# A change to a kernel

A Trainium2 kernel in Tile for eight cores. Each change is traced through the code before it is run; then its result is given, and at the end why.

## The inputs

From the reference program:

~~~python
kernel_name = 'mk_flamingo_gated_d1_seqx_r4_59b707'
~~~

The reference program's inputs, by name, type and shape, before any split over the cores:

~~~text
x: bfloat16 [4, 512, 256]
ctx_1024: bfloat16 [4, 512, 256]
g_xattn: bfloat16 [1]
g_ffn: bfloat16 [1]
L0_xattn_wq: bfloat16 [256, 256]
L0_xattn_bq: bfloat16 [256]
L0_xattn_wk: bfloat16 [256, 256]
L0_xattn_bk: bfloat16 [256]
L0_xattn_wv: bfloat16 [256, 256]
L0_xattn_bv: bfloat16 [256]
L0_ffn_Wq: bfloat16 [256, 256]
L0_ffn_Wk_c: bfloat16 [256, 64]
L0_ffn_Wv_c: bfloat16 [256, 64]
L0_ffn_Wk: bfloat16 [64, 256]
L0_ffn_Wv: bfloat16 [64, 256]
L0_ffn_Wo: bfloat16 [256, 256]
L0_ffn_W_shared_in: bfloat16 [256, 1024]
L0_ffn_W_shared_out: bfloat16 [512, 256]
L0_ffn_W1_shared: bfloat16 [256, 1024]
L0_ffn_W2_experts: bfloat16 [8, 512, 256]
L0_ffn_Wg_gate: bfloat16 [256, 2]
L0_ffn_We_gate: bfloat16 [256, 8]
L0_ffn_group_bias: bfloat16 [2]
L0_ffn_expert_bias: bfloat16 [8]
L0_ffn_norm1_w: bfloat16 [256]
L0_ffn_norm2_w: bfloat16 [256]
~~~

## The kernel

This version passes the check below.

~~~python
import numpy as np
import ml_dtypes
import concourse.bass as bass
import concourse.tile as tile
from concourse.masks import make_identity
from concourse import mybir
from concourse.libnrt import (
    PhysicalAddress,
    get_dma_mask_from_physical,
    logical_to_physical_core_id,
)
from concourse.kernels.custom_comms.operand import DstId, remote_transfer
F32 = mybir.dt.float32
F16 = mybir.dt.float16
BF = mybir.dt.bfloat16
AF = mybir.ActivationFunctionType
OP = mybir.AluOpType
AX = mybir.AxisListType
BATCH = ("core_a", "core_b")
def input_shard_spec():
    return {
        "x": (BATCH, "hbm", None),
        "ctx_1024": (BATCH, None, None),
    }
def _tables():
    ident = np.eye(128)
    mask = np.zeros((128, 8, 128), np.float32)
    for h in range(8):
        mask[h * 16:(h + 1) * 16, h, :] = 1
    p = np.arange(128) % 16
    inv = 1.0 / 10000.0 ** (np.arange(0, 16, 2, dtype=np.float32) / 16)
    ang = np.arange(512, dtype=np.float32)[None, :] * inv[p // 2][:, None].astype(np.float32)
    rope = np.stack([np.cos(ang), np.sin(ang)], 1).reshape(128, 2, 2, 256)
    rope = np.ascontiguousarray(rope.transpose(2, 0, 1, 3)).astype(np.float32)
    return ident, mask, rope
def _engines(mask, n, skip=0):
    es = [e for e in range(16) if mask >> e & 1 and not skip >> e & 1][:n]
    assert len(es) == n
    return sum(1 << e for e in es)
SHIFT2 = 24.0
SUM_MAX = 1e25
class Kern:
    def __init__(self, tc, ins, outs):
        self.tc, self.nc, self.ins, self.outs = tc, tc.nc, ins, outs
    def load(self):
        nc, ins, cp = self.nc, self.ins, self.cp
        _, mask, rope = _tables()
        t = lambda shape, dt, name: cp.tile(shape, dt, name=name)
        I = lambda k: ins["L0_xattn_" + k]
        Fn = lambda k: ins["L0_ffn_" + k]
        bc = lambda ap, n: ap[:].rearrange("(o n) -> o n", o=1).broadcast_to([128, n])
        rows = lambda ap: ap[:, :].rearrange("(c p) o -> p c o", p=128)
        self.x_bf = t([128, 2, 256], BF, "x_bf")
        nc.sync.dma_start(out=self.x_bf[:], in_=ins["x"][0].rearrange("(c p) d -> p c d", p=128))
        self.wnat = {k: t([128, 2, 256], BF, "n" + k) for k in ("wk", "wq", "wv")}
        nc.scalar.dma_start(out=self.wnat["wk"][:], in_=rows(I("wk")))
        self.ctx = t([128, 4, 256], BF, "ctx")
        nc.sync.dma_start(out=self.ctx[:], in_=ins["ctx_1024"][0].rearrange("(c p) d -> p c d", p=128))
        self.bias = t([128, 3, 256], BF, "bias")
        nc.sync.dma_start(out=self.wnat["wq"][:], in_=rows(I("wq")))
        nc.sync.dma_start(out=self.bias[:, 1, :], in_=bc(I("bk"), 256))
        nc.sync.dma_start(out=self.bias[:, 0, :], in_=bc(I("bq"), 256))
        self.mask = t([128, 8, 128], F16, "mask")
        nc.sync.dma_start(out=self.mask[:], in_=nc.inline_tensor(mask.astype(np.float16), name="hmask")[:])
        nc.sync.dma_start(out=self.wnat["wv"][:], in_=rows(I("wv")))
        nc.sync.dma_start(out=self.bias[:, 2, :], in_=bc(I("bv"), 256))
        self.warm = t([128, 1], F32, "warm")
        nc.vector.memset(self.warm[:], 0.0)
        nc.scalar.activation(self.warm[:], self.warm[:], AF.Exp)
        self.ident = t([128, 128], BF, "ident")
        make_identity(nc, self.ident[:])
        self.identh = t([128, 128], F16, "identh")
        nc.gpsimd.tensor_copy(self.identh[:], self.ident[:])
        self.eps = t([128, 1], F32, "eps")
        nc.vector.memset(self.eps[:], 1e-6)
        self.mhalf = t([128, 2], F32, "mhalf")
        nc.gpsimd.memset(self.mhalf[:], -0.5)
        self.avg = t([128, 1], BF, "avg")
        nc.vector.memset(self.avg[:], 1.0 / 128)
        self.idle = t([128, 512], BF, "idle")
        nc.vector.memset(self.idle[:], 0.0)
        self.keep_warm(6)
        self.one = t([128, 1], BF, "one")
        nc.vector.memset(self.one[:], 1.0)
        self.g = t([128, 2], BF, "g")
        self.tg = t([128, 2], F32, "tg")
    def load_late(self):
        nc, ins, cp = self.nc, self.ins, self.cp
        rope = _tables()[2]
        t = lambda shape, dt, name: cp.tile(shape, dt, name=name)
        Fn = lambda k: ins["L0_ffn_" + k]
        bc = lambda ap, n: ap[:].rearrange("(o n) -> o n", o=1).broadcast_to([128, n])
        rows = lambda ap: ap[:, :].rearrange("(c p) o -> p c o", p=128)
        self.Wc = t([128, 2, 128], BF, "Wc")
        nc.sync.dma_start(out=self.Wc[:, :, 0:64], in_=rows(Fn("Wk_c")))
        nc.sync.dma_start(out=self.Wc[:, :, 64:128], in_=rows(Fn("Wv_c")))
        self.Wkv = t([128, 256], BF, "Wkv")
        nc.sync.dma_start(out=self.Wkv[0:64, :], in_=Fn("Wk")[:, :])
        nc.sync.dma_start(out=self.Wkv[64:128, :], in_=Fn("Wv")[:, :])
        self.Wq = t([128, 2, 256], BF, "Wq")
        nc.sync.dma_start(out=self.Wq[:], in_=rows(Fn("Wq")))
        self.rope = t([128, 2, 256], F32, "rope")
        half = nc.sync.partition_id() % 2
        rt = nc.inline_tensor(rope, name="ropetab")
        nc.sync.dma_start(out=self.rope[:], in_=rt[bass.ds(half, 1)].rearrange("o p a t -> (o p) a t"))
        self.Wo = t([128, 2, 256], BF, "Wo")
        nc.sync.dma_start(out=self.Wo[:], in_=rows(Fn("Wo")))
        nc.gpsimd.dma_start(out=self.g[:, 0:1], in_=bc(ins["g_xattn"], 1))
        nc.gpsimd.dma_start(out=self.g[:, 1:2], in_=bc(ins["g_ffn"], 1))
        self.n1 = t([128, 256], BF, "n1")
        nc.gpsimd.dma_start(out=self.n1[:], in_=bc(Fn("norm1_w"), 256))
        self.n2 = t([128, 256], BF, "n2")
        nc.gpsimd.dma_start(out=self.n2[:], in_=bc(Fn("norm2_w"), 256))
        self.Wg = t([128, 2, 10], BF, "Wg")
        nc.gpsimd.dma_start(out=self.Wg[:, :, 0:2], in_=rows(Fn("Wg_gate")))
        nc.gpsimd.dma_start(out=self.Wg[:, :, 2:10], in_=rows(Fn("We_gate")))
        self.gb = t([128, 10], BF, "gb")
        nc.gpsimd.dma_start(out=self.gb[:, 0:2], in_=bc(Fn("group_bias"), 2))
        nc.gpsimd.dma_start(out=self.gb[:, 2:10], in_=bc(Fn("expert_bias"), 8))
        self.W1 = t([128, 2, 1024], BF, "W1")
        nc.sync.dma_start(out=self.W1[:], in_=rows(Fn("W1_shared")))
        self.Ws = t([128, 2, 1024], BF, "Ws")
        nc.sync.dma_start(out=self.Ws[:], in_=rows(Fn("W_shared_in")))
        self.Wso = t([128, 4, 256], BF, "Wso")
        nc.sync.dma_start(out=self.Wso[:], in_=rows(Fn("W_shared_out")))
        self.W2 = t([128, 8, 4, 256], BF, "W2")
        for j in range(4):
            nc.sync.dma_start(
                out=self.W2[:, 2 * j:2 * j + 2], in_=Fn("W2_experts")[2 * j:2 * j + 2].rearrange("e (c p) d -> p e c d", p=128))
    def evac(self, eng, dst, src, scale=1.0):
        nc = self.nc
        if eng == "act":
            nc.scalar.activation(dst, src, AF.Copy, scale=scale)
        elif scale == 1.0:
            nc.vector.tensor_copy(dst, src)
        else:
            nc.vector.tensor_scalar(dst, src, scale, None, op0=OP.mult)
    def wtile(self, shape, dt, name):
        return self.wp.tile(shape, dt, name=name, tag="w")
    def stile(self, shape, dt, name):
        return self.scp.tile(shape, dt, name=name, tag="s")
    def ftile(self, shape, dt, name):
        return self.fp.tile(shape, dt, name=name, tag="f")
    def otile(self, shape, dt, name):
        return self.op.tile(shape, dt, name=name, tag="o")
    def transpose2(self, dst, src, eng, ps=None):
        nc = self.nc
        if ps is None:
            ps = self.wtile([128, 2, 128], F16, "tps")
        for c in range(2):
            nc.tensor.transpose(ps[:, c, :], src[:, c * 128:(c + 1) * 128], self.identh[:])
        self.evac(eng, dst, ps[:])
    def qblocks(self, dst, qT, grp):
        src = qT.rearrange("p (o t) -> p o t", o=1).broadcast_to([128, 8, 128])
        self.nc.vector.tensor_tensor(dst[:, grp], src, self.mask[:], op=OP.mult)
    def keep_warm(self, n):
        ps = self.wtile([128, 512], F32, "warm_ps")
        for _ in range(n):
            self.nc.tensor.matmul(ps[:], lhsT=self.idle[:, 0:128], rhs=self.idle[:], start=True, stop=True)
    def S(self, i):
        nc = self.nc
        qblk, grp, kt, _, _, _, shift = self.steps[i]
        s = self.stile([128, 8, 128], F32, "s_ps")
        for a in range(2):
            nc.tensor.matmul(s[:, 4 * a:4 * a + 4, :], lhsT=kt(), rhs=qblk()[:, grp, 4 * a:4 * a + 4, :], start=True, stop=True)
        p = self.pp.tile([128, 8, 128], BF, name="p_sb")
        self.exp = nc.scalar.activation(p[:], s[:], AF.Exp, bias=-shift).ins
        self.probs[i] = p
    def P(self, i):
        nc = self.nc
        _, grp, _, v, o_ps, first, _ = self.steps[i]
        p = self.probs.pop(i)
        for h in range(8):
            nc.tensor.matmul(o_ps()[:, grp * 8 + h, :], lhsT=p[:, h, :], rhs=v()[:, grp * 8 + h, :],
                             start=first and h == 0, stop=True, skip_group_check=True)
    def normalized(self, o, o_ps, grp, slot):
        nc = self.nc
        rc = self.rcs[:, slot, grp * 8:grp * 8 + 8].rearrange("p (h o) -> p h o", o=1)
        nc.vector.reciprocal(rc, o_ps[:, grp * 8:grp * 8 + 8, 16:17])
        nc.vector.tensor_tensor(o.rearrange("p (h e) -> p h e", h=8), o_ps[:, grp * 8:grp * 8 + 8, 0:16],
                                rc.broadcast_to([128, 8, 16]), op=OP.mult)
    def start(self):
        tc, nc = self.tc, self.nc
        t = lambda shape, dt, name: self.cp.tile(shape, dt, name=name)
        self.rcs = t([128, 4, 16], F32, "rcs")
        st = t([128, 2, 6], F32, "bst")
        mv = t([128, 2, 2], F32, "bmv")
        rs = t([128, 2], F32, "brs")
        for qt in range(2):
            nc.vector.bn_stats(st[:, qt, :], self.x_bf[:, qt, :])
        for qt in range(2):
            nc.vector.bn_aggr(mv[:, qt, :], st[:, qt, :])
        nc.vector.tensor_scalar(rs[:], mv[:, :, 1], 1e-5, None, op0=OP.add)
        self.pow0 = nc.gpsimd.tensor_tensor(rs[:], rs[:], self.mhalf[:], op=OP.pow).ins
        wT = {}
        wT["wk"] = self.wtrans("wk", self.wtile, "act")
        ctxT = t([128, 2, 512], BF, "ctxT")
        cps = []
        for ic in range(2):
            cps.append(self.stile([128, 512], BF, "cps"))
            for c in range(4):
                nc.tensor.transpose(cps[ic][:, c * 128:(c + 1) * 128], self.ctx[:, c, ic * 128:(ic + 1) * 128], self.ident[:])
        self.evac("act", ctxT[:, 0, :], cps[0][:])
        wT["wq"] = self.wtrans("wq", self.wtile, "act")
        xn = t([128, 2, 256], F16, "xn")
        xnT = t([128, 2, 256], F16, "xnT")
        xps = self.otile([128, 2, 2, 128], F16, "xps")
        for qt in range(2):
            nc.vector.tensor_scalar(xn[:, qt, :], self.x_bf[:, qt, :], mv[:, qt, 0:1], rs[:, qt:qt + 1],
                                    op0=OP.subtract, op1=OP.mult)
            for c in range(2):
                nc.tensor.transpose(xps[:, c, qt, :], xn[:, qt, c * 128:(c + 1) * 128], self.identh[:])
        nc.vector.tensor_copy(ctxT[:, 1, :], cps[1][:])
        nc.vector.tensor_copy(xnT[:], xps[:].rearrange("p c q t -> p c (q t)"))
        bps = self.otile([128, 4], F32, "bps")
        bcol = t([128, 4], F32, "bcol")
        for j in range(4):
            nc.tensor.matmul(bps[:, j:j + 1], lhsT=self.bias[:, j // 2, (j % 2) * 128:(j % 2 + 1) * 128], rhs=self.avg[:],
                             start=True, stop=True, skip_group_check=True)
        nc.vector.tensor_copy(bcol[:], bps[:])
        kT = [t([128, 512], F16, "kT%d" % g) for g in range(2)]
        qT = [t([128, 256], F16, "qT%d" % g) for g in range(2)]
        self.qblk = [[t([128, 2, 8, 128], F16, "qblk%d%d" % (a, i)) for i in range(2)] for a in range(2)]
        self.kT1 = kT
        self.v1 = [t([128, 16, 17], BF, "v%d" % c) for c in range(4)]
        for c in range(4):
            nc.gpsimd.memset(self.v1[c][:, :, 16:17], 1.0)
        for qt in range(2):
            nc.gpsimd.memset(self.vv[qt][0][:, :, 16:17], 1.0)
        def kq(grp):
            gs = slice(grp * 128, (grp + 1) * 128)
            ps = self.wtile([128, 512], F32, "pk")
            for ic in range(2):
                nc.tensor.matmul(ps[:], lhsT=wT["wk"][:, ic, gs], rhs=ctxT[:, ic, :], start=(ic == 0), stop=(ic == 1))
            nc.scalar.activation(kT[grp][:], ps[:], AF.Identity, bias=bcol[:, 2 + grp:3 + grp])
            ps = self.wtile([128, 256], F32, "pq")
            for ic in range(2):
                nc.tensor.matmul(ps[:], lhsT=wT["wq"][:, ic, gs], rhs=xnT[:, ic, :], start=(ic == 0), stop=(ic == 1))
            nc.vector.tensor_scalar(qT[grp][:], ps[:], bcol[:, grp:grp + 1], 0.25, op0=OP.add, op1=OP.mult)
            self.qblocks(self.qblk[0][0], qT[grp][:, 0:128], grp)
        def values(c):
            ps = self.wtile([128, 256], F32, "pv")
            for ic in range(2):
                nc.tensor.matmul(ps[:], lhsT=ctxT[:, ic, c * 128:(c + 1) * 128], rhs=wT["wv"][:, ic, :],
                                 start=(ic == 0), stop=(ic == 1))
            nc.vector.tensor_tensor(self.v1[c][:, :, 0:16], ps[:].rearrange("p (h e) -> p h e", h=16),
                                    self.bias[:, 2, :].rearrange("p (h e) -> p h e", h=16), op=OP.add)
        kq(0)
        kq(1)
        wT["wv"] = self.wtrans("wv", self.otile, "act")
        self.S(0)
        self.S(1)
        values(0)
        values(1)
        values(2)
        self.S(2)
        self.P(0)
        values(3)
        self.S(3)
        self.P(1)
        for grp in range(2):
            self.qblocks(self.qblk[0][1], qT[grp][:, 128:256], grp)
    def wtrans(self, k, pool, eng):
        nc = self.nc
        ps = pool([128, 2, 256], BF, "wps")
        for oc in range(2):
            for ic in range(2):
                nc.tensor.transpose(ps[:, ic, oc * 128:(oc + 1) * 128],
                                    self.wnat[k][:, oc, ic * 128:(ic + 1) * 128], self.ident[:])
        w = self.cp.tile([128, 2, 256], BF, name="T" + k)
        self.evac(eng, w[:], ps[:])
        return w
    def compose(self):
        nc = self.nc
        with self.tc.issue_after(self.exp):
            nc.scalar.activation(self.tg[:], self.g[:], AF.Tanh)
        t = lambda shape, dt, name: self.cp.tile(shape, dt, name=name)
        pair = lambda ap: ap.rearrange("p (a two) -> p a two", two=2)
        ps = self.wtile([128, 2, 128], BF, "pwc")
        for ic in range(2):
            nc.tensor.transpose(ps[:, ic, :], self.Wc[:, ic, :], self.ident[:])
        WcT = t([128, 2, 128], BF, "WcT")
        nc.vector.tensor_copy(WcT[:], ps[:])
        yield
        self.Wkr = t([128, 2, 2, 256], F16, "Wkr")
        self.Wvf = t([128, 2, 256], F16, "Wvf")
        for ic in range(2):
            ps = self.wtile([128, 256], F32, "pwk")
            nc.tensor.matmul(ps[:], lhsT=WcT[0:64, ic, :], rhs=self.Wkv[0:64, :], start=True, stop=True)
            nc.vector.tensor_copy(self.Wkr[:, ic, 0, :], ps[:])
            d, s = pair(self.Wkr[:, ic, 1, :]), pair(self.Wkr[:, ic, 0, :])
            nc.gpsimd.tensor_scalar(d[:, :, 0], s[:, :, 1], -1.0, None, op0=OP.mult)
            nc.gpsimd.tensor_copy(d[:, :, 1], s[:, :, 0])
            ps = self.wtile([128, 256], F32, "pwv")
            nc.tensor.matmul(ps[:], lhsT=WcT[64:128, ic, :], rhs=self.Wkv[64:128, :], start=True, stop=True)
            nc.vector.tensor_copy(self.Wvf[:, ic, :], ps[:])
            yield
        self.Wqr = t([128, 2, 2, 256], BF, "Wqr")
        with self.tc.issue_after(self.pow0):
            for ic in range(2):
                nc.gpsimd.tensor_scalar(self.Wqr[:, ic, 0, :], self.Wq[:, ic, :], 0.25, None, op0=OP.mult)
                d, s = pair(self.Wqr[:, ic, 1, :]), pair(self.Wqr[:, ic, 0, :])
                nc.gpsimd.tensor_scalar(d[:, :, 0], s[:, :, 1], -1.0, None, op0=OP.mult)
                nc.gpsimd.tensor_copy(d[:, :, 1], s[:, :, 0])
            self.n2g = t([128, 256], F32, "n2g")
            nc.gpsimd.tensor_scalar(self.n2g[:], self.n2[:], self.tg[:, 1:2], None, op0=OP.mult)
    def middle(self, qt, exchange=True):
        nc, sp = self.nc, self.sp
        ev = "act" if qt else "dve"
        x1 = self.x1[qt]
        st = sp.tile([128, 2, 6], F32, name="cst")
        o = sp.tile([128, 256], F32, name="o_sb")
        for grp in range(2):
            gs = slice(grp * 128, (grp + 1) * 128)
            self.normalized(o[:, gs], self.o1[qt], grp, qt)
            nc.vector.scalar_tensor_tensor(x1[:, gs], o[:, gs], self.tg[:, 0:1], self.x_bf[:, qt, gs], op0=OP.mult, op1=OP.add)
            nc.vector.bn_stats(st[:, grp, :], x1[:, gs])
            if grp == 0:
                yield
        mv = sp.tile([128, 2], F32, name="cmv")
        nc.vector.bn_aggr(mv[:], st[:])
        rs = sp.tile([128, 1], F32, name="crs")
        nc.vector.tensor_scalar(rs[:], mv[:, 1:2], 1e-5, None, op0=OP.add)
        nc.gpsimd.tensor_tensor(rs[:], rs[:], self.mhalf[:, 0:1], op=OP.pow)
        srch = sp.tile([128, 256], F16, name="srch")
        nc.vector.tensor_scalar(srch[:], x1[:], mv[:, 0:1], rs[:], op0=OP.subtract, op1=OP.mult)
        yield
        srcT = sp.tile([128, 2, 128], F16, name="srcT")
        self.transpose2(srcT[:], srch[:], ev)
        yield
        rt = self.rope[:, :, qt * 128:(qt + 1) * 128].rearrange("p (o a) t -> p o a t", o=1).broadcast_to([128, 2, 2, 128])
        kown, vown = self.kk[qt][0], self.vv[qt][0]
        self.rotated(kown[:], self.Wkr, srcT, rt)
        ps = self.wtile([128, 256], F32, "pv2")
        for ic in range(2):
            nc.tensor.matmul(ps[:], lhsT=srcT[:, ic, :], rhs=self.Wvf[:, ic, :], start=(ic == 0), stop=(ic == 1))
        self.evac(ev, vown[:, :, 0:16], ps[:].rearrange("p (h e) -> p h e", h=16))
        if exchange:
            self.send([qt], self.cc.sems[qt])
        yield
        q2T = sp.tile([128, 2, 128], F16, name="q2T")
        self.rotated(q2T[:], self.Wqr, srcT, rt)
        for grp in range(2):
            self.qblocks(self.qblk[1][qt], q2T[:, grp, :], grp)
        nc.gpsimd.tensor_scalar(self.src[qt][:], x1[:], mv[:, 0:1], rs[:], op0=OP.subtract, op1=OP.mult)
    def rotated(self, dst, w, srcT, rt):
        nc = self.nc
        ps = self.wtile([128, 2, 2, 128], F32, "prot")
        for grp in range(2):
            for a in range(2):
                for ic in range(2):
                    nc.tensor.matmul(ps[:, grp, a, :], lhsT=w[:, ic, a, grp * 128:(grp + 1) * 128], rhs=srcT[:, ic, :],
                                     start=(ic == 0), stop=(ic == 1), skip_group_check=True)
        m = self.sp.tile([128, 2, 2, 128], F16, name="rot")
        nc.vector.tensor_tensor(m[:], ps[:], rt, op=OP.mult)
        nc.vector.tensor_tensor(dst, m[:, :, 0, :], m[:, :, 1, :], op=OP.add)
    def arms(self):
        for arm in self.tc.SwitchCoreId([mybir.EngineType.Pool], n=256):
            par = arm.node_id_4 & 1
            phys = [logical_to_physical_core_id(arm.logical - arm.logical % 8 + r, par, trn_type="TRN2") for r in range(8)]
            yield arm, phys, arm.logical % 8
    def send(self, qts, sem):
        cc = self.cc
        for arm, phys, me in self.arms():
            pa = PhysicalAddress.from_phys(phys[me ^ 1])
            mask = get_dma_mask_from_physical(phys[me], phys[me ^ 1])
            to = [DstId(rid=arm.pa.rid, pnc=pa.pnc)]
            m1 = _engines(mask, 8)
            m2 = _engines(mask, 8, m1)
            for qt in qts:
                (kown, koth), (vown, voth) = self.kk[qt], self.vv[qt]
                cc.remote_dma_fused([
                    remote_transfer(dst_ids=to, dma_engine_mask=m1, remote_sem=sem.sem, src=kown[:], dst=koth[:]),
                    remote_transfer(dst_ids=to, dma_engine_mask=m2, remote_sem=sem.sem, src=vown[:], dst=voth[:]),
                ])
        cc.wait_inc(sem, 16 * len(qts), acquire=[a for qt in qts for a in (self.kk[qt][1][:], self.vv[qt][1][:])])
    def rms_scale(self, u, name, eng):
        nc, sp = self.nc, self.sp
        junk = sp.tile([128, 256], BF, name="junk")
        ss = sp.tile([128, 1], F32, name="ss" + name)
        if eng == "act":
            nc.scalar.activation(junk[:], u, AF.Square, scale=1.0 / 16, accum_out=ss[:])
        else:
            nc.vector.scalar_tensor_tensor(junk[:], u, 1.0 / 256, u, op0=OP.mult, op1=OP.mult, accum_out=ss[:])
        rs = sp.tile([128, 1], F32, name="rr" + name)
        nc.vector.tensor_scalar(rs[:], ss[:], 1e-6, None, op0=OP.add)
        nc.gpsimd.tensor_tensor(rs[:], rs[:], self.mhalf[:, 0:1], op=OP.pow)
        return rs
    def hidden(self, w, fT, name, qt):
        nc = self.nc
        tile = self.wtile if self.fp is None else self.ftile
        ps = [tile([128, 4, 128], F32, name + "ab"[a]) for a in range(2)]
        for a in range(2):
            for c in range(4):
                for ic in range(2):
                    nc.tensor.matmul(ps[a][:, c, :], lhsT=w[:, ic, a * 512 + c * 128:a * 512 + (c + 1) * 128],
                                     rhs=fT[:, ic, :], start=(ic == 0), stop=(ic == 1), skip_group_check=True)
        return ps
    def swiglu(self, ps, name, pool):
        nc, sp = self.nc, self.sp
        th = sp.tile([128, 4, 128], F32, name="th")
        self.tanh = nc.scalar.activation(th[:], ps[0][:, :, :], AF.Tanh, scale=0.5).ins
        h = sp.tile([128, 4, 128], BF, name="hT" + name)
        u = sp.tile([128, 4, 128], F32, name="su")
        nc.vector.scalar_tensor_tensor(u[:], th[:], 1.0, ps[0][:, :, :], op0=OP.add, op1=OP.mult)
        if pool:
            bb = sp.tile([128, 4, 128], F32, name="bb")
            nc.scalar.activation(bb[:], ps[1][:, :, :], AF.Copy, scale=0.5)
            nc.gpsimd.tensor_tensor(h[:], u[:], bb[:], op=OP.mult)
        else:
            nc.vector.scalar_tensor_tensor(h[:], u[:], 0.5, ps[1][:, :, :], op0=OP.mult, op1=OP.mult)
        return h
    def gates(self, fT, tile):
        nc, sp = self.nc, self.sp
        ps = tile([128, 10], F32, "pg")
        for ic in range(2):
            nc.tensor.matmul(ps[:], lhsT=fT[:, ic, :], rhs=self.Wg[:, ic, :], start=(ic == 0), stop=(ic == 1))
        lg = sp.tile([128, 10], F32, name="lg")
        nc.vector.tensor_tensor(lg[:], ps[:], self.gb[:], op=OP.add)
        yield
        ng = sp.tile([128, 1], F32, name="ng")
        nc.vector.tensor_reduce(ng[:], lg[:, 0:2], axis=AX.X, op=OP.max, negate=True)
        pen = sp.tile([128, 2], F32, name="pen")
        nc.vector.tensor_scalar(pen[:, 0:1], lg[:, 0:1], lg[:, 1:2], -1e30, op0=OP.is_lt, op1=OP.mult)
        nc.vector.tensor_scalar(pen[:, 1:2], lg[:, 0:1], lg[:, 1:2], -1e30, op0=OP.is_ge, op1=OP.mult)
        eg = sp.tile([128, 2], F32, name="eg")
        sg = sp.tile([128, 1], F32, name="sg")
        nc.scalar.activation(eg[:], lg[:, 0:2], AF.Exp, bias=ng[:], accum_out=sg[:])
        le = sp.tile([128, 2, 4], F32, name="le")
        nc.vector.tensor_tensor(le[:], lg[:, 2:10].rearrange("p (a b) -> p a b", a=2),
                                pen[:].rearrange("p (a o) -> p a o", o=1).broadcast_to([128, 2, 4]), op=OP.add)
        lef = le[:].rearrange("p a b -> p (a b)")
        yield
        m8 = sp.tile([128, 8], F32, name="m8")
        nc.vector.max(m8[:], lef)
        yield
        ne = sp.tile([128, 1], F32, name="ne")
        nc.vector.tensor_scalar(ne[:], m8[:, 0:1], -1.0, None, op0=OP.mult)
        nc.vector.memset(m8[:, 2:8], 3e38)
        ee = sp.tile([128, 8], F32, name="ee")
        se = sp.tile([128, 1], F32, name="se")
        nc.scalar.activation(ee[:], lef, AF.Exp, bias=ne[:], accum_out=se[:])
        rep = sp.tile([128, 8], F32, name="rep")
        nc.vector.match_replace(out=rep[:], in_to_replace=m8[:], in_values=lef, imm_value=3.3e38)
        yield
        den = sp.tile([128, 1], F32, name="den")
        nc.vector.tensor_tensor(den[:], sg[:], se[:], op=OP.mult)
        nc.vector.reciprocal(den[:], den[:])
        keep = sp.tile([128, 8], F32, name="keep")
        nc.vector.scalar_tensor_tensor(keep[:], rep[:], 3.2e38, ee[:], op0=OP.is_ge, op1=OP.mult)
        yield
        w = sp.tile([128, 8], F32, name="wexp")
        nc.vector.tensor_scalar(w[:], keep[:], den[:], None, op0=OP.mult)
        self.wexp = w
    def ffn(self, qt):
        nc, sp = self.nc, self.sp
        ev = "act" if qt else "dve"
        tile = self.wtile
        sa = sp.tile([128, 256], F16, name="sa")
        for grp in range(2):
            self.normalized(sa[:, grp * 128:(grp + 1) * 128], self.o2[qt], grp, 2 + qt)
            yield
        saT = sp.tile([128, 2, 128], F16, name="saT")
        self.transpose2(saT[:], sa[:], ev, tile([128, 2, 128], F16, "tps"))
        yield
        ps = tile([128, 256], F32, "po")
        for ic in range(2):
            nc.tensor.matmul(ps[:], lhsT=saT[:, ic, :], rhs=self.Wo[:, ic, :], start=(ic == 0), stop=(ic == 1))
        u = sp.tile([128, 256], F32, name="u1")
        nc.vector.tensor_tensor(u[:], ps[:], self.src[qt][:], op=OP.add)
        yield
        rs = self.rms_scale(u[:], "a", ev)
        f = sp.tile([128, 256], F16, name="f16")
        nc.vector.scalar_tensor_tensor(f[:], u[:], rs[:], self.n1[:], op0=OP.mult, op1=OP.mult)
        fT = sp.tile([128, 2, 128], F16, name="fT")
        self.transpose2(fT[:], f[:], ev, tile([128, 2, 128], F16, "tps"))
        yield
        for _ in self.gates(fT, tile):
            pass
        w = self.wexp
        h = self.swiglu(self.hidden(self.W1, fT, "h1", qt), "r", False)
        yield
        sh = self.swiglu(self.hidden(self.Ws, fT, "h2", qt), "s", True)
        if qt == 1:
            dm = sp.tile([128, 1], F32, name="dm")
            with self.tc.issue_after(self.tanh):
                nc.scalar.activation(dm[:], self.eps[:], AF.Sqrt)
        yield
        ps = (self.otile if qt else self.wtile)([128, 256], F32, "psh")
        nc.tensor.matmul(ps[:], lhsT=self.identh[:], rhs=f[:], start=True, stop=False)
        acc = sp.tile([128, 256], F32, name="acc")
        first = True
        for b in range(4):
            ep = self.ftile([128, 2, 256], F32, "pe")[:, :, :]
            for c in range(4):
                nc.tensor.matmul(ep, lhsT=h[:, c, :], rhs=self.W2[:, 2 * b:2 * b + 2, c, :], start=(c == 0), stop=(c == 3))
            ys = []
            for j in range(2):
                e = 2 * b + j
                if b % 2 == 0:
                    y = sp.tile([128, 256], F16, name="ye%d" % j)
                    nc.scalar.activation(y[:], ep[:, j, :], AF.Copy, scale=w[:, e:e + 1])
                    ys.append(y)
                elif first:
                    first = False
                    nc.vector.tensor_scalar(acc[:], ep[:, j, :], w[:, e:e + 1], None, op0=OP.mult)
                else:
                    nc.vector.scalar_tensor_tensor(acc[:], ep[:, j, :], w[:, e:e + 1], acc[:], op0=OP.mult, op1=OP.add)
            if b % 2 == 0:
                held = ys
            else:
                for y in held:
                    nc.tensor.matmul(ps[:], lhsT=self.identh[:], rhs=y[:], start=False, stop=False)
            yield
        for c in range(4):
            nc.tensor.matmul(ps[:], lhsT=sh[:, c, :], rhs=self.Wso[:, c, :], start=False, stop=(c == 3))
        nc.vector.tensor_tensor(acc[:], ps[:], acc[:], op=OP.add)
        if qt == 0:
            rs = self.rms_scale(acc[:], "b", "dve")
        else:
            ss = sp.tile([128, 1], F32, name="ssb1")
            junk = sp.tile([128, 256], BF, name="junk")
            nc.scalar.activation(junk[:], acc[:], AF.Square, scale=1.0 / 16, accum_out=ss[:])
            sq = sp.tile([128, 1], F32, name="sqb")
            nc.scalar.activation(sq[:], ss[:], AF.Sqrt, bias=self.eps[:])
            rs = sp.tile([128, 1], F32, name="rsb")
            nc.vector.reciprocal(rs[:], sq[:])
        z = sp.tile([128, 256], F32, name="z")
        nc.vector.tensor_tensor(z[:], acc[:], self.n2g[:], op=OP.mult)
        yield
        nc.vector.scalar_tensor_tensor(self.yout[qt][:], z[:], rs[:], self.x1[qt][:], op0=OP.mult, op1=OP.add)
    def gather(self, sems, eng):
        tc, nc, cc = self.tc, self.nc, self.cc
        for arm, phys, me in self.arms():
            pa = PhysicalAddress.from_phys(phys[0])
            mask = _engines(get_dma_mask_from_physical(phys[me], phys[0]), 8)
            for qt in range(2):
                cc.remote_dma(self.every[qt][:, me], self.yout[qt][:], remote_sem=sems[qt], pid=pa.pnc,
                              routing_id=arm.pa.rid, dma_engine_mask=mask)
            if me == 0:
                for qt in range(2):
                    cc.wait_inc(sems[qt], 64, acquire=[self.every[qt][:]])
        out = self.outs[0][:, :, :].rearrange("a b d -> (a b d)").rearrange("(r c p d) -> c p r d", r=8, c=2, p=128)
        with tc.If(nc.partition_id() == 0):
            for qt in range(2):
                eng.dma_start(out=out[qt], in_=self.every[qt][:])
    def check_sums(self):
        nc, cc = self.nc, self.cc
        t = lambda shape, dt, name: self.cp.tile(shape, dt, name=name)
        rcs = self.rcs[:].rearrange("p a b -> p (a b)")
        ok = t([128, 64], F32, "ok")
        nc.vector.tensor_scalar(ok[:], rcs, 1.0 / SUM_MAX, None, op0=OP.is_ge)
        both = t([128, 64], F32, "okboth")
        cnt = t([128, 1], F32, "okcnt")
        nc.vector.scalar_tensor_tensor(both[:], rcs, SUM_MAX, ok[:], op0=OP.is_le, op1=OP.mult, accum_out=cnt[:])
        cntb = t([128, 1], BF, "okcntb")
        nc.vector.tensor_copy(cntb[:], cnt[:])
        ps = self.wtile([1, 1], F32, "okps")
        nc.tensor.matmul(ps[:], lhsT=cntb[:], rhs=self.one[:], start=True, stop=True)
        mine = t([1, 16], F32, "okmine")
        nc.vector.tensor_copy(mine[:], ps[:].broadcast_to([1, 16]))
        cc.remote_dma_broadcast_einops(self.okall[:], mine[:], remote_sem=cc.sems[4], repeat="R p f -> S p R f")
    def redo_if_unsafe(self):
        nc, tc, cc = self.nc, self.tc, self.cc
        t = lambda shape, dt, name: self.cp.tile(shape, dt, name=name)
        cc.wait_inc(cc.sems[4], 16, acquire=[self.okall[:]])
        tot = t([1, 1], F32, "oktot")
        nc.vector.tensor_reduce(tot[:], self.okall[:, :, 0], axis=AX.X, op=OP.add)
        bad = t([1, 1], mybir.dt.int32, "bad")
        nc.vector.tensor_scalar(bad[:], tot[:], 8 * 128 * 64 - 0.5, None, op0=OP.is_lt)
        rv = nc.values_load(bad[0:1, 0:1], min_val=0, max_val=1)
        with tc.If(rv > 0):
            self.redo()
    def attend_exact(self, qblk, kts, vts):
        nc, sp = self.nc, self.sp
        o_ps = self.otile([128, 16, 17], F32, "o_ps")
        for h in range(16):
            s = self.ftile([128, 512], F32, "sx")
            for j, kt in enumerate(kts):
                nc.tensor.matmul(s[:, j * 128:(j + 1) * 128], lhsT=qblk[:, h // 8, h % 8, :],
                                 rhs=kt[h // 8], start=(j == 0), stop=(j == 3), skip_group_check=True)
            mx = sp.tile([128, 1], F32, name="mx")
            nc.vector.tensor_reduce(mx[:], s[:], axis=AX.X, op=OP.max, negate=True)
            p = sp.tile([128, 512], BF, name="px")
            nc.scalar.activation(p[:], s[:], AF.Exp, bias=mx[:])
            pt = self.wtile([128, 4, 128], BF, "ptx")
            for j in range(4):
                nc.tensor.transpose(pt[:, j, :], p[:, j * 128:(j + 1) * 128], self.ident[:])
            ptb = sp.tile([128, 4, 128], BF, name="ptx_sb")
            nc.vector.tensor_copy(ptb[:], pt[:])
            for j in range(4):
                nc.tensor.matmul(o_ps[:, h, :], lhsT=ptb[:, j, :], rhs=vts[j][:, h, :],
                                 start=(j == 0), stop=(j == 3), skip_group_check=True)
        return o_ps
    def redo(self):
        cc = self.cc
        chunk = lambda g, c: self.kT1[g][:, c * 128:(c + 1) * 128]
        for qt in range(2):
            self.o1[qt] = self.attend_exact(self.qblk[0][qt], [[chunk(g, c) for g in range(2)] for c in range(4)], self.v1)
            for _ in self.middle(qt, False):
                pass
        self.send([0, 1], cc.sems[5])
        kts = [[self.kk[q][o][:, g, :] for g in range(2)] for o in range(2) for q in range(2)]
        vts = [self.vv[q][o] for o in range(2) for q in range(2)]
        for qt in range(2):
            self.o2[qt] = self.attend_exact(self.qblk[1][qt], kts, vts)
            for _ in self.ffn(qt):
                pass
        self.gather([cc.sems[6], cc.sems[7]], self.nc.gpsimd)
    def run(self):
        nc = self.nc
        t = lambda shape, dt, name: self.cp.tile(shape, dt, name=name)
        self.x1 = [t([128, 256], F32, "x1_%d" % i) for i in range(2)]
        self.src = [t([128, 256], F32, "src%d" % i) for i in range(2)]
        self.o1, self.o2, self.probs, self.steps = {}, {}, {}, []
        def acc(store, qt):
            def get():
                if qt not in store:
                    store[qt] = self.otile([128, 16, 17], F32, "o_ps")
                return store[qt]
            return get
        for qt in range(2):
            for grp in range(2):
                for c in range(4):
                    self.steps.append((lambda qt=qt: self.qblk[0][qt], grp,
                                       lambda grp=grp, c=c: self.kT1[grp][:, c * 128:(c + 1) * 128],
                                       lambda c=c: self.v1[c], acc(self.o1, qt), grp == 0 and c == 0, 0.0))
        for qt in range(2):
            for kq in range(2):
                for oth in range(2):
                    for grp in range(2):
                        self.steps.append((lambda qt=qt: self.qblk[1][qt], grp,
                                           lambda kq=kq, oth=oth, grp=grp: self.kk[kq][oth][:, grp, :],
                                           lambda kq=kq, oth=oth: self.vv[kq][oth], acc(self.o2, qt),
                                           (kq, oth, grp) == (0, 0, 0), SHIFT2))
        self.spool = self.tc.psum_pool(name="sps", bufs=2)
        self.scp = self.spool.__enter__()
        E = mybir.EngineType
        S, P = self.S, self.P
        with self.tc.manual_schedule(engines={E.Activation, E.DVE, E.PE, E.Pool, E.SP}):
            self.load()
            self.start()
            self.load_late()
        with self.tc.manual_schedule(engines={E.PE}):
            m = [self.middle(0), self.middle(1)]
            comp = self.compose()
            f = [self.ffn(0), self.ffn(1)]
            def go(g, n=1):
                for _ in range(n):
                    next(g, None)
            at = {5: [comp], 6: [comp], 7: [comp], 8: [comp], 6.5: [m[0]], 9: [m[0]], 12: [m[0]], 13: [m[0]], 14: [m[0]]}
            for i in range(4, 18):
                S(i)
                P(i - 2)
                if i in at:
                    go(at[i][0])
                if i == 6 or i == 16:
                    go(m[i // 16])
            go(m[1])
            S(18)
            P(16)
            S(19)
            P(17)
            P(18)
            self.keep_warm(4)
            go(m[1])
            P(19)
            go(m[1], 2)
            for i in range(20, 32):
                S(i)
                if i >= 22:
                    P(i - 2)
                if i in (24, 25, 26, 27, 30, 31):
                    go(f[0])
            P(30)
            go(f[1])
            P(31)
            go(f[1])
            self.spool.__exit__(None, None, None)
            with self.tc.psum_pool(name="fps", bufs=4) as self.fp:
                for k, n in [(0, 1), (1, 1), (0, 1), (1, 1), (0, 2), (1, 3), (0, 9), (1, 20)]:
                    go(f[k], n)
                    if k == 1 and n == 3:
                        self.check_sums()
                self.gather(self.cc.sems[2:4], nc.sync)
        with self.tc.psum_pool(name="xps", bufs=4) as self.fp:
            self.redo_if_unsafe()
def kernel(tc, ins, outs):
    nc = tc.nc
    k = Kern(tc, ins, outs)
    with (
        tc.sbuf_pool(name="const", bufs=1) as k.cp,
        tc.sbuf_pool(name="work", bufs=2) as k.sp,
        tc.sbuf_pool(name="probs", bufs=4) as k.pp,
        tc.psum_pool(name="wps", bufs=3) as k.wp,
        tc.psum_pool(name="ops", bufs=1) as k.op,
    ):
        k.fp = None
        t = lambda shape, dt, name: k.cp.tile(shape, dt, name=name)
        k.kk = [[t([128, 2, 128], F16, "k%d%d" % (i, a)) for a in range(2)] for i in range(2)]
        k.vv = [[t([128, 16, 17], BF, "vv%d%d" % (i, a)) for a in range(2)] for i in range(2)]
        k.every = [t([128, 8, 256], BF, "every%d" % i) for i in range(2)]
        k.yout = [t([128, 256], BF, "yout%d" % i) for i in range(2)]
        k.okall = t([1, 8, 16], F32, "okall")
        shared = [k.okall[:], *[a[:] for a in k.every], *[k.kk[i][1][:] for i in range(2)], *[k.vv[i][1][:] for i in range(2)]]
        with tc.collective(replica_groups=[list(range(8))], shared_outs=shared, sems=8) as k.cc:
            k.run()
~~~

## The check

Each version is built for the chip and then run in the instruction-level simulator with its race detector on. The run must end, and the outputs must be finite and agree with the reference within bounds. A version can fail by a data race, a semaphore race, a deadlock, NaN or inf, wrong values, a read of memory that it has not written, or a refusal by the build. The simulator fills memory that was never written with NaN and refuses most reads of bytes that still belong to an earlier tile. Tile gives a tile its slot at its first write; tiles of one tag take their slots in the order in which the code first writes them, while other ready work may be reordered; a deadlock over slots is found when the kernel is built.

## Change 1, to the kernel above

~~~diff
--- before.py
+++ after.py
@@ -529,21 +529,21 @@
         nc.vector.tensor_tensor(z[:], acc[:], self.n2g[:], op=OP.mult)
         yield
         nc.vector.scalar_tensor_tensor(self.yout[qt][:], z[:], rs[:], self.x1[qt][:], op0=OP.mult, op1=OP.add)
-    def gather(self, sems, eng):
+    def gather(self, sems, every, eng):
         tc, nc, cc = self.tc, self.nc, self.cc
         for arm, phys, me in self.arms():
             pa = PhysicalAddress.from_phys(phys[0])
             mask = _engines(get_dma_mask_from_physical(phys[me], phys[0]), 8)
             for qt in range(2):
-                cc.remote_dma(self.every[qt][:, me], self.yout[qt][:], remote_sem=sems[qt], pid=pa.pnc,
+                cc.remote_dma(every[qt][:, me], self.yout[qt][:], remote_sem=sems[qt], pid=pa.pnc,
                               routing_id=arm.pa.rid, dma_engine_mask=mask)
             if me == 0:
                 for qt in range(2):
-                    cc.wait_inc(sems[qt], 64, acquire=[self.every[qt][:]])
+                    cc.wait_inc(sems[qt], 64, acquire=[every[qt][:]])
         out = self.outs[0][:, :, :].rearrange("a b d -> (a b d)").rearrange("(r c p d) -> c p r d", r=8, c=2, p=128)
         with tc.If(nc.partition_id() == 0):
             for qt in range(2):
-                eng.dma_start(out=out[qt], in_=self.every[qt][:])
+                eng.dma_start(out=out[qt], in_=every[qt][:])
     def check_sums(self):
         nc, cc = self.nc, self.cc
         t = lambda shape, dt, name: self.cp.tile(shape, dt, name=name)
@@ -567,7 +567,7 @@
         tot = t([1, 1], F32, "oktot")
         nc.vector.tensor_reduce(tot[:], self.okall[:, :, 0], axis=AX.X, op=OP.add)
         bad = t([1, 1], mybir.dt.int32, "bad")
-        nc.vector.tensor_scalar(bad[:], tot[:], 8 * 128 * 64 - 0.5, None, op0=OP.is_lt)
+        nc.vector.tensor_scalar(bad[:], tot[:], 8 * 128 * 64 + 0.5, None, op0=OP.is_lt)
         rv = nc.values_load(bad[0:1, 0:1], min_val=0, max_val=1)
         with tc.If(rv > 0):
             self.redo()
@@ -606,7 +606,7 @@
             self.o2[qt] = self.attend_exact(self.qblk[1][qt], kts, vts)
             for _ in self.ffn(qt):
                 pass
-        self.gather([cc.sems[6], cc.sems[7]], self.nc.gpsimd)
+        self.gather([cc.sems[6], cc.sems[7]], self.every[2:4], self.nc.gpsimd)
     def run(self):
         nc = self.nc
         t = lambda shape, dt, name: self.cp.tile(shape, dt, name=name)
@@ -682,7 +682,7 @@
                     go(f[k], n)
                     if k == 1 and n == 3:
                         self.check_sums()
-                self.gather(self.cc.sems[2:4], nc.sync)
+                self.gather(self.cc.sems[2:4], self.every[0:2], nc.sync)
         with self.tc.psum_pool(name="xps", bufs=4) as self.fp:
             self.redo_if_unsafe()
 def kernel(tc, ins, outs):
@@ -699,7 +699,7 @@
         t = lambda shape, dt, name: k.cp.tile(shape, dt, name=name)
         k.kk = [[t([128, 2, 128], F16, "k%d%d" % (i, a)) for a in range(2)] for i in range(2)]
         k.vv = [[t([128, 16, 17], BF, "vv%d%d" % (i, a)) for a in range(2)] for i in range(2)]
-        k.every = [t([128, 8, 256], BF, "every%d" % i) for i in range(2)]
+        k.every = [t([128, 8, 256], BF, "every%d" % i) for i in range(4)]
         k.yout = [t([128, 256], BF, "yout%d" % i) for i in range(2)]
         k.okall = t([1, 8, 16], F32, "okall")
         shared = [k.okall[:], *[a[:] for a in k.every], *[k.kk[i][1][:] for i in range(2)], *[k.vv[i][1][:] for i in range(2)]]
~~~

### Trace

1. Hunks in order.
 - `gather(self, sems, every, eng)`: the landing tiles become a parameter, used as remote destination, acquire operand and DMA source.
 - `redo_if_unsafe`: threshold `8 * 128 * 64 - 0.5` becomes `+ 0.5`; touches `bad`, `rv` and the branch.
 - `redo`: calls `gather` with `self.every[2:4]`, semaphores 6 and 7, the gpsimd queue.
 - `run`: calls `gather` with `self.every[0:2]`, semaphores 2 and 3, the sync queue.
 - `kernel`: `every` has 4 tiles of [128, 8, 256] bf16; `shared` grows from 7 to 9 entries.

2. Threshold. Per partition `cnt` is at most 64, exact in bf16. The ones-matmul adds 128 partitions: 8192. Eight cores give `tot` = 65536. The old test 65536 < 65535.5 is 0; the new test 65536 < 65536.5 is 1, and 65536.5 is exact in fp32. No smaller `tot` gives 0 either. All eight cores see the same eight values, so all take `redo`, and none waits for a peer that skipped it. `rv` = 1 lies in `max_val=1`. The recomputation that was only built before now always runs, so its code decides the result.

3. Space. Each new tile costs 8*256*2 = 4096 B per partition, 8 KiB more in all. The constants come to about 105 KiB with the four tiles, the work pool at two buffers about 46 KiB, the probabilities 8 KiB. That is near 160 KiB, far from the roughly 208 KiB usable. PSUM is unchanged: 3 banks for `w`, 1 for `o`, 4 for `xps`. Closed.

4. Do the slices name real tiles? `self.every[2:4]` has length 2, indexed by `qt` 0 and 1; `every[qt][:, me]` is [128, 256], matching `yout`. All four enter `shared` through `*[a[:] for a in k.every]`. Closed.

5. Could a fast core's second gather overwrite data that core 0 still stores from the first? The first lands in `every0`/`every1`; the second in `every2`/`every3`. Core 0 reads the latter only after `cc.wait_inc(sems[qt], 64, ...)`. Eight cores each with 8 engines give 64, once on semaphores 6 and 7, used nowhere else. All 2048 columns are written, since `me` runs 0 to 7. No reuse and no unwritten bytes.

6. The second send writes `kk[qt][1]` and `vv[qt][1]` on the peer. Can the peer still be reading them for its first pass? Its last reads are S(31) and P(31). `normalized` then fills `rcs` slots 2 and 3 from `o2`. `check_sums`, called after f[1]'s third-to-last-batch step, reads all of `rcs` and broadcasts. The generators confirm it: f[0] passed both `normalized` calls by the sixth go; f[1] got two goes before the loop, which write both groups of slot 3. The sender passes `cc.wait_inc(cc.sems[4], 16, ...)` only with all eight contributions in (two increments each). So every peer read precedes every second write. Closed by that wait.

7. `middle(qt, False)` rewrites `kown` and `vown`, sources of the first send. The peer counted 16 increments on `sems[qt]` before its attention, hence before its sums arrived. The first send has read its source. Semaphore 5: two quarters of data, 8+8 increments for each `qt`, 32 in total, matching `16 * len(qts)`. One wait covers all 32, so a partial count cannot release it.

8. `yout` is rewritten by the second `ffn` while the first gather may still read it as a remote source. On core 3, say, no printed wait is for that send. The write is a traced access to a tile the earlier transfer reads, which is what the dependency tracking covers; how the collective object reports local completion is not printed. This is the residual risk, together with the two stores to `outs[0]`: sync queue first, gpsimd queue second, same bytes. The Trainium skill's DMA page says two DMAs are ordered only by waiting for the completion semaphore; the semaphores come from the tracked write-after-write on the output, and both stores were already traced in the built kernel.

9. Values of `attend_exact`, first stage. `qblk[0][qt]`, `kT1`, `v1`, `x_bf` and `tg` are constants, not overwritten since. Head 0: four score matmuls into columns 0–127 up to 384–511 of one bank, start only at j = 0. The PSUM page of the Trainium skill says a start clears the bank's bits, so j = 1..3 overwrite and the whole 512 columns are defined. Head 9 uses `kt[1]` and `qblk[:, 1, 1, :]`; head 15 `qblk[:, 1, 7, :]`. `mx` holds minus the maximum, so `Exp` is at most 1 and the row sum at least about 1.

10. The probabilities are transposed chunk by chunk, bf16 through a bf16 identity into a bf16 tile of 1024 B. Then `o_ps[:, h, :]` accumulates over j with a start per head. Could head 1's start spoil head 0? It clears bits, not data, and head 0's group of four is finished by then, as TensorE writes land in program order. Column 16 of `vts` is the ones column: `v1` and `vv[qt][0]` memset, `vv[qt][1]` received whole from the peer, 17 columns included.

11. Second stage. `kts` and `vts` both run `o` outer, `q` inner, so keys and values pair up: (q,o) = (0,0), (1,0), (0,1), (1,1). Softmax is indifferent to that order. `middle` rewrites own keys, `qblk[1]`, `x1`, `src` with the same formulas, and `evac` leaves the ones column alone.

12. Slots. `o` has one buffer: `o_ps` for qt 0 is last read in `middle`'s `normalized`, before the next `attend_exact` writes. In `ffn(1)` `psh` follows the last read of `o2[1]`. `f` has four: `sx` singly, then h1a, h1b, h2a, h2b, then `pe`, each reuse after its reader. This order was in the build that passed, and the slices change none of it.

13. Weighing. The forced branch computes the same function with a maximum-subtracted softmax, all cores enter it, and semaphore totals fit. The riskiest new access is the second remote write into core 0, closed by `self.every[2:4]` being separate tiles; the peer's key and value overwrite is closed by the wait on `sems[4]`. What remains open is local completion of the first `yout` send, a possible data race but not one the printed lines show. The forecast is a pass.

Verdict before the run: it passes the check (chance of passing: 80 in 100).

### Result

The version passed the check.

## Why change 1 passed

A near version failed with a data race:

~~~text
concourse.bass_interp.WorkerRaceCondition: Worker process crashed during simulation: 1 (exit code 1)
Worker 1 raised bass_rust.RaceCondition: Multi-core race on every0_117: prior op issued by core 0, current op issued by core 0 (detected on core 0)
WRITE(every0_117) without proper synchronization with prior op READ(every0_117) that updates DMAHW7_88 to 48, but this WRITE only waited on DMAHW7_88 >= 32. The prior op is SDMA packets on HWDGE queue of SP (qSPDynamicHW) engines 0,1,2,3,4,5,6,7,8,9,10,11,12,13,14,15 (#22 on engine 0).
[cut]
~~~

From that version to this one:

~~~diff
--- before.py
+++ after.py
@@ -530,5 +530,5 @@
         yield
         nc.vector.scalar_tensor_tensor(self.yout[qt][:], z[:], rs[:], self.x1[qt][:], op0=OP.mult, op1=OP.add)
-    def gather(self, sems, eng):
+    def gather(self, sems, every, eng):
         tc, nc, cc = self.tc, self.nc, self.cc
         for arm, phys, me in self.arms():
@@ -536,13 +536,13 @@
             mask = _engines(get_dma_mask_from_physical(phys[me], phys[0]), 8)
             for qt in range(2):
-                cc.remote_dma(self.every[qt][:, me], self.yout[qt][:], remote_sem=sems[qt], pid=pa.pnc,
+                cc.remote_dma(every[qt][:, me], self.yout[qt][:], remote_sem=sems[qt], pid=pa.pnc,
                               routing_id=arm.pa.rid, dma_engine_mask=mask)
             if me == 0:
                 for qt in range(2):
-                    cc.wait_inc(sems[qt], 64, acquire=[self.every[qt][:]])
+                    cc.wait_inc(sems[qt], 64, acquire=[every[qt][:]])
         out = self.outs[0][:, :, :].rearrange("a b d -> (a b d)").rearrange("(r c p d) -> c p r d", r=8, c=2, p=128)
         with tc.If(nc.partition_id() == 0):
             for qt in range(2):
-                eng.dma_start(out=out[qt], in_=self.every[qt][:])
+                eng.dma_start(out=out[qt], in_=every[qt][:])
     def check_sums(self):
         nc, cc = self.nc, self.cc
@@ -607,5 +607,5 @@
             for _ in self.ffn(qt):
                 pass
-        self.gather([cc.sems[6], cc.sems[7]], self.nc.gpsimd)
+        self.gather([cc.sems[6], cc.sems[7]], self.every[2:4], self.nc.gpsimd)
     def run(self):
         nc = self.nc
@@ -683,5 +683,5 @@
                     if k == 1 and n == 3:
                         self.check_sums()
-                self.gather(self.cc.sems[2:4], nc.sync)
+                self.gather(self.cc.sems[2:4], self.every[0:2], nc.sync)
         with self.tc.psum_pool(name="xps", bufs=4) as self.fp:
             self.redo_if_unsafe()
@@ -700,5 +700,5 @@
         k.kk = [[t([128, 2, 128], F16, "k%d%d" % (i, a)) for a in range(2)] for i in range(2)]
         k.vv = [[t([128, 16, 17], BF, "vv%d%d" % (i, a)) for a in range(2)] for i in range(2)]
-        k.every = [t([128, 8, 256], BF, "every%d" % i) for i in range(2)]
+        k.every = [t([128, 8, 256], BF, "every%d" % i) for i in range(4)]
         k.yout = [t([128, 256], BF, "yout%d" % i) for i in range(2)]
         k.okall = t([1, 8, 16], F32, "okall")
~~~

The threshold `8 * 128 * 64 + 0.5` exceeds the largest `tot`, 65536, so every core now runs `redo` and gathers twice. The easiest break is the second gather landing in the first one's tiles.

On core 0, `eng.dma_start(out=out[qt], in_=every[qt][:])` reads a landing tile on the SP queue. In the near version both gathers named the same two tiles. Its message gives a WRITE of `every0_117` against a READ by SP's SDMA packets: the READ raises DMAHW7_88 to 48, but the WRITE waited only for 32. Both were issued by core 0. The message does not print the writing line, but in the code only that store reads `every0` on the SP queue and only `cc.remote_dma` writes it, so the pair is that store and core 0's own second `cc.remote_dma` into slice 0. A peer has no printed wait on core 0's store either.

The rule comes from the message and the DMA page: a DMA's data is settled only at its full completion count. Here `self.every[2:4]` and `range(4)` remove the pair, because the second gather writes `every2` and `every3`, which no earlier DMA reads.

The kernel before the change also shared the tiles. Its test `- 0.5` kept `redo` from running with valid sums. Second-pass keys and values are safe because `redo` depends on `okall`, which is read after all 16 increments.

On a chip. No chip run of this version is shown, and a pass in the simulator leaves that open.

The trace in hindsight. The forecast was right, for the real reason; step 5 decided it, with separate landing tiles and 64 increments on semaphores 6 and 7.
Step 3: "about 46 KiB" is false. The large work tiles sum to 20480 B, so two buffers with the small tiles come to about 42 KiB.
Step 6: "after f[1]'s third-to-last-batch step" is false. `f[1]` has had 2+1+1+3 = 7 goes, which end after the second `swiglu`, before any expert batch.
Step 6: "Closed by that wait" is loose: `cc.wait_inc` holds no engine; the read of `okall` that feeds `rv` waits.
Step 8 rested on unprinted tracking. The near message shows a wait of 32 where 48 was needed, but for a remote write into a landing tile, not for the accesses of step 8. The pass settles `yout` and the two output stores for the simulator only.

To carry over. When a change makes a rarely taken second remote gather run, check that its landing tiles are not still being read by the first gather's store, since the senders' dependencies may not wait for that store's full count.
